# A change to a kernel

A Trainium2 kernel in raw Bass. Each change is traced through the code before it is run; then its result is given, and at the end why.

## The inputs

From the reference program:

~~~python
kernel_name = 'mk_metaformer_d1_conv_nchw512_r4_9f839a'
_drawn_inputs = setup_inputs
def setup_inputs(seed: int=0):
    np.random.seed(seed)
    _w = jnp.asarray
    def _rec_inputs():
        import jax
        import jax.numpy as jnp
        _gk = jax.random.key(seed)
        x = -0.0003957 + 1 * jax.random.normal(jax.random.fold_in(_gk, 1), (8, 128, 56, 56), jnp.float32)
        return x
    x = _rec_inputs()
    def _L0_conv_setup():
        import jax, jax.numpy as jnp
        import numpy as np
        KSZ = 7
        HEADS = 16
        DIM = 128
        key = jax.random.key(seed)
        k0, k1, k2, k3 = jax.random.split(key, 4)
        B, C, H, W = (8, DIM, 56, 56)
        x = jax.random.normal(k0, (B, C, H, W), jnp.float32)
        qkv_w = jax.random.normal(k1, (3 * C, C), jnp.float32) * 0.02
        rpb = jax.random.normal(k2, (HEADS, 2 * KSZ - 1, 2 * KSZ - 1), jnp.float32) * 0.02
        proj_w = jax.random.normal(k3, (C, C), jnp.float32) * 0.02
        proj_b = jnp.zeros((C,), jnp.float32)
        return {'x': x, 'qkv_w': qkv_w, 'rpb': rpb, 'proj_w': proj_w, 'proj_b': proj_b}
    _L0_conv_all = _L0_conv_setup()
    _L0_conv_in = {k: v for k, v in _L0_conv_all.items() if k in ('qkv_w', 'rpb', 'proj_w', 'proj_b')}
    del _L0_conv_all
    def _L0_ffn_setup():
        import jax, jax.numpy as jnp
        import numpy as np
        TOP_K = 2
        key = jax.random.key(seed)
        ks = jax.random.split(key, 6)
        B, T, C, E, H = (4, 1024, 128, 8, 512)
        x = jax.random.normal(ks[0], (B, T, C), dtype=jnp.float32)
        W_router = jax.random.normal(ks[1], (C, E), dtype=jnp.float32) * 0.02
        W1 = jax.random.normal(ks[2], (E, C, H), dtype=jnp.float32) * 0.02
        b1 = jnp.zeros((E, H), dtype=jnp.float32)
        W2 = jax.random.normal(ks[3], (E, H, C), dtype=jnp.float32) * 0.02
        b2 = jnp.zeros((E, C), dtype=jnp.float32)
        return {'x': x, 'W_router': W_router, 'W1': W1, 'b1': b1, 'W2': W2, 'b2': b2}
    _L0_ffn_all = _L0_ffn_setup()
    _L0_ffn_in = {k: v for k, v in _L0_ffn_all.items() if k in ('W_router', 'W1', 'b1', 'W2', 'b2')}
    del _L0_ffn_all
    return {'x': x, 'L0_conv_qkv_w': _L0_conv_in['qkv_w'], 'L0_conv_rpb': _L0_conv_in['rpb'], 'L0_conv_proj_w': _L0_conv_in['proj_w'], 'L0_conv_proj_b': _L0_conv_in['proj_b'], 'L0_ffn_W_router': _L0_ffn_in['W_router'], 'L0_ffn_W1': _L0_ffn_in['W1'], 'L0_ffn_b1': _L0_ffn_in['b1'], 'L0_ffn_W2': _L0_ffn_in['W2'], 'L0_ffn_b2': _L0_ffn_in['b2']}
def setup_inputs(seed=0):
    import zlib
    import numpy as np
    out = dict(_drawn_inputs(seed))
    spreads = {'L0_conv_proj_b': (0.0, 0.1), 'L0_ffn_b1': (0.0, 0.376), 'L0_ffn_b2': (0.0, 0.1)}
    factors = {'L0_conv_qkv_w': 5.569, 'L0_conv_rpb': 8.0, 'L0_conv_proj_w': 5.564}
    for name, (base, spread) in spreads.items():
        noise = np.random.default_rng([zlib.crc32(name.encode()), seed]).standard_normal(out[name].shape)
        drawn = base * np.exp(spread * noise) if base else spread * noise
        out[name] = jnp.asarray(drawn.astype(out[name].dtype))
    for name, factor in factors.items():
        out[name] = (out[name] * factor).astype(out[name].dtype)
    return out
~~~

## The kernel

This version passes the check below. Parts that the changes do not touch are left out, as marked.

~~~python
from contextlib import ExitStack
import numpy as np
import concourse.bass as bass
from concourse import mybir
FP32 = mybir.dt.float32
BF16 = mybir.dt.bfloat16
FP16 = mybir.dt.float16
I32 = mybir.dt.int32
U32 = mybir.dt.uint32
ALU = mybir.AluOpType
ACT = mybir.ActivationFunctionType
AX = mybir.AxisListType
C, H, W = 128, 56, 56
HEADS, HD, KSZ = 16, 8, 7
IMG = H * W
TS = 4
KW = TS + KSZ - 1
NKEY = KW * KW
NQ = TS * TS
STRIP = TS * W
PAIR = 2 * STRIP
NSTRIP = H // TS
NPAIR = NSTRIP // 2
NTILE = W // TS
UNITS = NTILE // 2
UPP = 2 * UNITS
# ... lines 27 to 30 left out
VW = 2 * 64 + 1
E, FF = 8, 512
T = 512
TOK = 448
QT = 4
FC = FF // 128
LAG = 3
UNROLL = 8
QRING = 4
MASKED = -1.0e30
TURN = 128 + NQ + 8 + 128
GRUN = (GW - 1) * PADW + GW
ROWW = 2 * 128 + 4
XR = 4
MR = 8
ZR = 8
TOKENS = 8 * IMG
NT = (2 * TOKENS - E) // T + E
DUMMY = NT - -(-2 * TOKENS // T)
NTHR = -(-TOKENS // T)
CAP = (NTHR + 1) * T
TAB = {}
TABW = 0
for name_, width_ in (("strict", HALF), ("order", E), ("caps", E), ("dest", 2 * QT), ("ndest", 4 * (E + DUMMY)), ("thr", NTHR),
                      ("tri", (E + 1) * E), ("iota", NT)):
    TAB[name_] = TABW
    TABW += width_
L_T, L_V, L_P, L_H, L_F = 3, 4, 5, 6, 7
RING = 4
HRING = 8
# ... lines 61 to 66 stand in the diff
    PAIRS = B * NPAIR
    CT = NTOK // TOK
    FIRST = LAG + 4
    assert (PAIRS - 1 - FIRST) % UNROLL == 0 and UNROLL % 2 == 0
    xv = x.rearrange("b c h w -> c b (h w)")
    ov = out.rearrange("b c h w -> c b (h w)")
    with ExitStack() as ctx:
        def sb(name, shape, dt=FP32):
            return ctx.enter_context(nc.sbuf_tensor(name, shape, dt))
        def ps(name, shape, dt=FP32):
            return ctx.enter_context(nc.psum_tensor(name, shape, dt))
        def sem(name):
            return ctx.enter_context(nc.semaphore(name))
        v_pix = nc.dram_tensor("v_pix", (B * IMG, VW), FP32, kind="Internal").ap()
        bias_rows = nc.dram_tensor("bias_rows", (3, 128, 3 * 4 * NKEY), FP32, kind="Internal").ap()
        x1 = nc.dram_tensor("x1", (C, NTOK), FP32, kind="Internal").ap()
        xrows = nc.dram_tensor("xrows", (E * CAP + DUMMY * T, ROWW // 2), I32, kind="Internal").ap()
        yrows = nc.dram_tensor("yrows", (2 * NTOK + (E + DUMMY) * T, C), FP32, kind="Internal").ap()
        pad_rows = nc.dram_tensor("pad_rows", (HEADS, PADW * PADW), FP32, kind="Internal").ap()
        cst_sb = sb("cst_sb", [128, TURN + 128])
        ident = cst_sb[:, 0:128]
        fold = cst_sb[:, 128:128 + NQ]
        own = cst_sb[:, 128 + NQ:128 + NQ + 8]
        avg = cst_sb[:, 128 + NQ + 8:TURN]
        proj_w_sb = sb("proj_w_sb", [C, C])
        proj_b_sb = sb("proj_b_sb", [C, 1])
        stage1 = sb("stage1", [128, E * FF])
        tab = sb("tab", [128, TABW])
        cap = sb("cap", [HALF, 2, E])
# ... lines 96 to 104 left out
        def early(c, n):
            return isinstance(c, int) and c < n
        sm = ExitStack()
        def asb(name, shape, dt=FP32):
            return sm.enter_context(nc.sbuf_tensor(name, shape, dt))
        qkv_w_sb = asb("qkv_w_sb", [C, 3 * C])
        bias = stage1[:, 0:3 * 3 * 4 * NKEY].rearrange("p (r c t k) -> p r c t k", r=3, c=3, t=2)
        near = asb("near", [128, 2, 3, 4, NKEY])
        kimg = asb("kimg", [C, 2, IMG], BF16)
        kimg_h, kimg_l = kimg[:, 0], kimg[:, 1].bitcast(FP16)
        qring = asb("qring", [C, QRING * 2 * STRIP])
        xin = asb("xin", [C, PAIR])
        xres = asb("xres", [C, 2, STRIP])
        qexp = held[:].rearrange("p (a s t h q) -> p a s t h q", a=2, s=2, t=NTILE, h=HEADS)
        none = asb("none", [128, C])
        lost = asb("lost", [128, 4 * (E + DUMMY), 2], I32)
        qexp_h = qexp.bitcast(BF16)[:, :, :, :, :, 1::2]
        qexp_l = qexp.bitcast(FP16)[:, :, :, :, :, 0::2]
        qring_h = qring[:].bitcast(BF16)
        qring_l = qring[:].bitcast(FP16)
        vwin = asb("vwin", [NKEY, 2, NTILE, VW])
        xc = asb("xc", [C, PAIR])
        sq = asb("sq", [C, PAIR])
        xn = asb("xn", [C, PAIR])
        ve = asb("ve", [HALF, 4])
        rstd = asb("rstd", [HALF, 4])
        wmask = asb("wmask", [128, 3, 3, NKEY])
        gath = asb("gath", [128, 2, GW * PADW])
        pad = asb("pad", [HEADS, PADW, PADW])
        vrow = asb("vrow", [HALF, NROW, VW])
        sc = asb("sc", [128, RING, 4, NKEY])
# ... lines 136 to 142 stand in the diff
        om = asb("om", [128, 2, UNITS, 4, 64])
        osb = asb("osb", [C, 2, STRIP])
        powc = asb("powc", [HALF, QT])
        eps = asb("eps", [HALF, 1])
        one = asb("one", [HALF, 1])
        xt = asb("xt", [C, 2, TOK])
        xtr = asb("xtr", [HALF, QT, C])
        wr_sb = asb("wr_sb", [C, E])
        wrm = asb("wrm", [C, E])
        strict_b = asb("strict_b", [128, HALF], BF16)
        ones_b = asb("ones_b", [128, HALF], BF16)
        bns = asb("bns", [HALF, QT, 6])
        mv = asb("mv", [HALF, QT, 2])
        ve2 = asb("ve2", [HALF, QT])
        rs = asb("rs", [HALF, 2, QT])
        nm = asb("nm", [HALF, QT])
        nmr = asb("nmr", [HALF, 2, QT])
        lg = asb("lg", [HALF, QT, E])
        top = asb("top", [HALF, QT, 8])
        at = asb("at", [HALF, QT, 8], U32)
        atf = asb("atf", [HALF, QT, 2])
        hot = asb("hot", [HALF, 2, 2, QT, E], BF16)
        hots = asb("hots", [HALF, 2, QT, E], BF16)
        gap = asb("gap", [HALF, QT])
        gapr = asb("gapr", [HALF, QT])
        eg = asb("eg", [HALF, QT])
        eg1 = asb("eg1", [HALF, QT])
        prod = asb("prod", [HALF, 2, QT, E])
        idxf = asb("idxf", [HALF, 2, QT])
        idx = asb("idx", [HALF, 2, 2, QT], U32)
        xnf = asb("xnf", [HALF, QT, C])
        destf = asb("destf", [HALF, 2 * QT], I32)
        ahead = asb("ahead", [HALF, 2 * QT], I32)
        rows = asb("rows", [HALF, 2, 2, QT, ROWW // 2])
        rowsb = rows[:].bitcast(BF16)
        om_h = om[:].bitcast(BF16)[:, :, :, :, 1::2]
        rowsi = rows[:].bitcast(I32)
# ... lines 180 to 193 stand in the diff
        s = {n: sem(n) for n in names}
        with nc.Block() as block:
            def pairs(eng, body):
                for I in range(LAG):
                    body(I, None, I % 2)
                for I in range(LAG, FIRST):
                    body(I, I - LAG, (I - LAG) % 2)
                with eng.Fori(FIRST, PAIRS - UNROLL, UNROLL) as I:
                    for r in range(UNROLL):
                        body(I + r, I + r - LAG, (FIRST + r - LAG) % 2)
                body(PAIRS - 1, PAIRS - 1 - LAG, (PAIRS - 1 - LAG) % 2)
                for J in range(PAIRS - LAG, PAIRS):
                    body(None, J, J % 2)
            def ring(m, par):
                assert 2 * UPP % RING == 0
                return (UPP * par + m) % RING
            def back(J, m, par, d):
                return (J, m - d, par) if m >= d else (J - 1, m - d + UPP, 1 - par)
            SUBTRACTED = ()
            def subtracted(m):
                return m in SUBTRACTED
            def reached(J, m, d):
                return m >= d or not (isinstance(J, int) and J == 0)
            FOLD, EVICT, PROJECT = UNITS - 1 + L_F, UNITS + L_F, UNITS + L_F + 1
            def strip_ends(J, m, par, d):
                if (m - d) % UNITS or not reached(J, m, d):
                    return None
                Jp, mp, _ = back(J, m, par, d)
                return Jp, mp // UNITS
            def within(value, low, high):
                if isinstance(value, int):
# ... lines 225 to 237 left out
            def _(sp):
# ... lines 239 to 244 left out
                def load_x(I):
                    b = I // NPAIR
                    src = bass.AP(x.tensor, b * (C * IMG) + (I % NPAIR) * PAIR, [[IMG, C], [1, PAIR]])
                    if not (isinstance(I, int) and I == 0):
# ... lines 249 to 254 left out
                def spread_q(J, par):
                    sp.wait_ge(s["q_out"], J + 1)
                    if isinstance(J, int) and J < 2:
                        sp.wait_ge(s["zeroed"], par + 1)
                    else:
                        sp.wait_ge(s["s_done"], UPP * (J - 1))
                    for h in range(HEADS):
                        sp.dma_start(qexp[h * HD:(h + 1) * HD, par, :, :, h, :].rearrange("p s t q -> p (s t) q"),
                                     qring[h * HD:(h + 1) * HD, bass.ds((J % QRING) * PAIR, PAIR)]
                                     .rearrange("p (t q) -> p t q", q=NQ)).then_inc(s[f"q_exp{par}"], 16)
                def windows(J, st, tail):
                    sp.wait_ge(s["v_store"], V_DMAS * (PAIRS if tail else J + 2))
                    if not (isinstance(J, int) and J == 0):
                        sp.wait_ge(s["av_done"], UPP * J - UPP + UNITS * (st + 1))
                    at = ((J // NPAIR) * IMG + krow(J, st) * W) * VW
                    for kr in range(KW):
                        src = bass.AP(v_pix.tensor, at + (kr * W + 1) * VW, [[VW, KW], [TS * VW, NTILE - 2], [1, VW]])
                        sp.dma_start(vwin[kr * KW:(kr + 1) * KW, st, 1:NTILE - 1], src).then_inc(s[f"v_in{st}"], 16)
                    for t, c0 in ((0, 0), (NTILE - 1, W - KW)):
                        src = bass.AP(v_pix.tensor, at + c0 * VW, [[W * VW, KW], [VW, KW], [1, VW]])
                        sp.dma_start(vwin[:, st, t], src).then_inc(s[f"v_in{st}"], 16)
                def load_res(J, st):
                    b = J // NPAIR
                    if not (isinstance(J, int) and J == 0):
# ... lines 279 to 289 left out
                def body(I, J, par):
# ... lines 291 to 294 left out
                    fetch = I is not None and not (isinstance(I, int) and I == PAIRS - 1)
# ... lines 296 to 305 left out
                    more = not (isinstance(J, int) and J == PAIRS - 1)
# ... lines 307 to 323 left out
                    if isinstance(J, int) and J == 0:
# ... lines 325 to 329 left out
                def put_null(at_, k):
                    to = xrows[at_, :].rearrange("(g p) w -> p g w", p=128)
                    sp.dma_start(to[:, :, 0:C], none[:].bitcast(I32).unsqueeze(1).to_broadcast([128, 4, C])).then_inc(s["null_in"], 16)
# ... lines 333 to 340 left out
                sp.wait_ge(s["s_done"], UPP * PAIRS)
# ... lines 342 to 350 left out
            def _(pe):
# ... lines 352 to 359 left out
                def turn():
                    pe.wait_ge(s["gath_in"], 16 * HEADS)
                    for blk in range(2):
                        mm = pe.matmul(bank[4 + blk][:, 0:GRUN], cst_sb[:, TURN:TURN + 128], gath[:, blk, 0:GRUN],
                                       start=True, stop=True)
                    mm.then_inc(s["turned"], 1)
                def a_mean(I):
                    pe.wait_ge(s["x_in"], 16 * I + 16)
                    if not (isinstance(I, int) and I == 0):
                        pe.wait_ge(s["v_out"], I)
                    pe.matmul(ps_a[:, 0:PAIR], avg, xin[:], start=True, stop=True).then_inc(s["mean_done"], 1)
                def a_var(I):
                    pe.wait_ge(s["sq_done"], I + 1)
                    for n in range(4):
                        mm = pe.matmul(ps_a[0:HALF, n:n + 1], sq[:, n * HALF:(n + 1) * HALF], avg[:, 0:1],
                                       start=True, stop=True)
                    mm.then_inc(s["var_done"], 1)
                def a_spread(I):
# ... lines 378 to 380 left out
                    for n in range(4):
                        mm = pe.matmul(ps_a[:, n * HALF:(n + 1) * HALF], rstd[:, n:n + 1].to_broadcast([HALF, 128]),
                                       ident[0:HALF, 0:HALF], start=True, stop=True)
                    mm.then_inc(s["spread_done"], 1)
# ... lines 385 to 390 left out
                def a_v(I):
                    pe.wait_ge(s["k_out"], I + 1)
                    for n in range(NROW):
                        mm = pe.matmul(ps_a[0:HALF, n * C:(n + 1) * C], xn[:, n * HALF:(n + 1) * HALF],
                                       qkv_w_sb[:, 2 * C:3 * C], start=True, stop=True)
                    mm.then_inc(s["v_done"], 1)
# ... lines 397 to 400 left out
                def scores(J, m, par):
# ... lines 402 to 404 left out
                    if m >= 2 or not (isinstance(J, int) and J == 0):
                        pe.wait_ge(s["max_done"], UPP * J + m - 1)
                    base = krow(J, st) * W
                    for t in range(2):
                        tile = 2 * u + t
                        k0 = min(max(TS * tile - 3, 0), W - KW)
                        k_h, k_l = (bass.AP(half.tensor, half.offset + base + k0, [list(half.ap[0]), [W, KW], [1, KW]])
                                    for half in (kimg_h, kimg_l))
                        for blk in range(2):
                            q_h, q_l = (half[:, par, st, tile, 8 * blk:8 * blk + 8, :].rearrange("p h q -> p (h q)")
                                        for half in (qexp_h, qexp_l))
                            for n, (a_, b_) in enumerate(((q_h, k_h), (q_h, k_l), (q_l, k_h))):
                                mm = pe.matmul(ps_s[m % 2][:, 2 * t + blk, :], a_, b_, start=n == 0, stop=n == 2)
                    mm.then_inc(s["s_done"], 1)
                def transposes(J, m, par):
                    n = UPP * J + m
                    pe.wait_ge(s["exp_done"], n + 1)
                    if not (isinstance(n, int) and n < 2):
                        pe.wait_ge(s["th_done"], n - 1)
                    for k in range(4):
                        mm = pe.transpose(ps_t[m % 2][0:NKEY, k * 128:(k + 1) * 128], pr[:, ring(m, par), k, :], ident)
                    mm.then_inc(s["t_done"], 1)
                def weigh(J, m, par):
                    n = UPP * J + m
                    st, u = divmod(m, UNITS)
                    pe.wait_ge(s["th_done"], n + 1)
                    if u == 0:
                        pe.wait_ge(s[f"v_in{st}"], WIN_DMAS * J + WIN_DMAS)
                    if not (isinstance(n, int) and n < 2):
# ... lines 434 to 440 stand in the diff
                    pe.wait_ge(s["oml_done"], UPP * J + UNITS * (st + 1))
                    if not (isinstance(J, int) and J == 0 and st == 0):
                        pe.wait_ge(s["proj_out"], 2 * J + st)
                    if st == 0 and not early(J, 2):
                        pe.wait_ge(s["r_cap"], J)
                    for t in range(NTILE):
                        for n, part in enumerate((om_h, oml)):
                            mm = pe.matmul(ps_o[:, t * NQ:(t + 1) * NQ],
                                           part[:, st, t // 2, 2 * (t % 2):2 * (t % 2) + 2, :].rearrange("p b c -> p (b c)"),
                                           fold_b[:], start=n == 0, stop=n == 1)
                    mm.then_inc(s["o_done"], 1)
                def r_turn(Q, par):
                    pe.wait_ge(s[f"r_x{par}"], 16 * (Q // 2) + 16)
                    pe.wait_ge(s["ve_done"], min(Q + LAG + 3, PAIRS) if isinstance(Q, int) else Q + LAG + 3)
                    if not early(Q, 1):
                        pe.wait_ge(s["r_lg"], Q)
                    for n in range(QT):
                        mm = pe.transpose(ps_a[0:HALF, n * C:(n + 1) * C], xt[:, par, n * HALF:(n + 1) * HALF], ident)
                    mm.then_inc(s["r_t"], 1)
                def r_logits(Q, par):
                    pe.wait_ge(s["r_turned"], Q + 1)
                    for n in range(QT):
                        mm = pe.matmul(ps_a[0:HALF, n * E:(n + 1) * E], xt[:, par, n * HALF:(n + 1) * HALF], wrm[:],
                                       start=True, stop=True)
                    mm.then_inc(s["r_logit"], 1)
                def r_positions(Q, par):
                    pe.wait_ge(s["r_hots"], Q + 1)
                    pe.wait_ge(s["r_cap"], Q + 1)
                    pe.wait_ge(s["proj_out"], min(2 * Q + 4, 2 * PAIRS) if isinstance(Q, int) else 2 * Q + 4)
                    n = (QT + 1) * E
                    ps_pos = bank[6][:, STRIP:STRIP + n]
                    pe.matmul(ps_pos[0:HALF, 0:n], ident[0:HALF, 0:HALF],
                              cap[:, par].unsqueeze(1).to_broadcast([HALF, QT + 1, E]), start=True, stop=False)
                    h = hots[:, par].rearrange("p n e -> p (n e)")
                    pe.matmul(ps_pos[0:HALF, 0:QT * E], strict_b[0:HALF, :], h, start=False, stop=False)
                    for d in range(1, QT + 1):
                        mm = pe.matmul(ps_pos[0:HALF, d * E:n], ones_b[0:HALF, :], h[:, 0:n - d * E],
                                       start=False, stop=d == QT)
                    mm.then_inc(s["r_pos"], 1)
                R_STEPS = {4: r_turn, 5: r_logits, 10: r_positions}
                A_STEPS = {1: a_mean, 3: a_var, 8: a_spread, 9: a_q, 10: a_k, 12: a_v}
                def body(I, J, par):
                    if J is not None:
                        pe.wait_ge(s["k_out"], J + 2 if not isinstance(J, int) else min(J + 2, PAIRS))
                    for m in range(UPP):
                        st, u = divmod(m, UNITS)
                        if J is not None:
                            scores(J, m, par)
                            for d, step in ((L_T, transposes), (L_V, weigh)):
                                if reached(J, m, d):
                                    step(*back(J, m, par, d))
# ... lines 492 to 495 left out
                        if J is None and I == LAG - 1 and m == UPP - 1:
# ... lines 497 to 502 left out
                for m in range(L_F + 2):
                    for d, step in ((L_T, transposes), (L_V, weigh)):
                        if m < d:
                            step(*back(PAIRS, m, PAIRS % 2, d))
# ... lines 507 to 513 left out
            def _(v):
# ... lines 515 to 522 left out
                for i in range(2):
                    v.tensor_copy(ps_own[i], own.unsqueeze(1).to_broadcast([128, 4, 8]))
# ... lines 525 to 536 left out
                def a_norm(I):
                    v.wait_ge(s["spread_done"], I + 1)
                    v.tensor_tensor(xn[:], xc[:], ps_a[:, 0:PAIR], ALU.mult).then_inc(s["xn_done"], 1)
                def a_q_l(I):
                    v.wait_ge(s["q_h"], I + 1)
                    for st in range(2):
                        hi, lo = (bass.AP(half.tensor, half.offset + 2 * ((I % QRING) * PAIR + st * STRIP) + odd,
                                          [list(half.ap[0]), [2 * TS, TS], [2 * NQ, NTILE], [2, TS]])
                                  for half, odd in ((qring_h, 1), (qring_l, 0)))
                        i = v.tensor_tensor(out=lo, in0=ps_a[:, st * STRIP:(st + 1) * STRIP]
                                                   .rearrange("p (r t c) -> p r t c", r=TS, c=TS),
                                                   in1=hi, op=ALU.subtract)
                    i.then_inc(s["q_out"], 1)
                def a_k_l(I):
                    v.wait_ge(s["k_h"], I + 1)
                    at_ = bass.ds(within(I % NPAIR, 0, NPAIR - 1) * PAIR, PAIR)
                    v.tensor_tensor(kimg_l[:, at_], ps_a[:, 0:PAIR], kimg_h[:, at_], ALU.subtract).then_inc(s["k_out"], 1)
                def add_bias(J, m, par):
                    st, u = divmod(m, UNITS)
                    n = UPP * J + m
                    v.wait_ge(s["s_done"], n + 1)
                    if reached(J, m, RING):
                        v.wait_ge(s["exp_done"], n - RING + 1)
                    ct = 0 if u == 0 else (2 if u == UNITS - 1 else 1)
                    if u == 0:
                        v.wait_ge(s[f"near_in{st}"], 16 * J + 16)
                    v.nop(nofuse=True)
                    for k in range(4):
                        i = v.tensor_tensor_reduce(out=sc[:, ring(m, par), k, :], in0=ps_s[m % 2][:, k, :], in1=near[:, st, ct, k, :],
# ... lines 566 to 584 stand in the diff
                    st, u = divmod(m, UNITS)
# ... lines 586 to 597 stand in the diff
                    at = xres[:, st, :]
                    v.scalar_tensor_tensor(out=at, in0=ps_o, scalar=proj_b_sb[:, 0:1], in1=at,
                                           op0=ALU.add, op1=ALU.add).then_inc(s["proj_out"], 1)
                def moments(c, par):
                    v.wait_ge(s["r_turned"], c + 1)
                    for n in range(QT):
                        v.bn_stats(bns[:, n], xtr[:, n])
                def spreads(c, par):
                    v.drain()
                    for n in range(QT):
                        i = v.bn_aggr(mv[:, n], bns[:, n])
                    i.then_inc(s["r_stat"], 1)
                def choose(c, par):
                    v.wait_ge(s["r_logit"], c + 1)
                    v.tensor_copy(lg[:].rearrange("p n e -> p (n e)"), ps_a[0:HALF, 0:QT * E]).then_inc(s["r_lg"], 1)
                def rank(c, par):
                    v.drain()
                    for n in range(QT):
                        v.max(top[:, n], lg[:, n])
                    v.drain()
                    for n in range(QT):
                        i = v.max_index(at[:, n], top[:, n], lg[:, n])
                    i.then_inc(s["r_top"], 1)
                    v.tensor_tensor(gap[:], top[:, :, 1], top[:, :, 0], ALU.subtract).then_inc(s["r_gap"], 1)
                def pick_two(c, par):
                    v.wait_ge(s["r_top"], c + 1)
                    v.tensor_copy(atf[:], at[:, :, 0:2]).then_inc(s["r_atf"], 1)
                    v.wait_ge(s["r_atf"], c + 1)
                    v.tensor_tensor(hot[:, par], tcol("order", E, HALF).unsqueeze(1).unsqueeze(1).to_broadcast([HALF, 2, QT, E]),
                                    atf[:].rearrange("p n j -> p j n").unsqueeze(3).to_broadcast([HALF, 2, QT, E]),
# ... lines 628 to 630 left out
                def true_gap(c, par):
                    v.wait_ge(s["r_pow"], c + 1)
                    v.wait_ge(s["r_gap"], c + 1)
                    v.tensor_tensor(gapr[:], gap[:], rs[:, par], ALU.mult).then_inc(s["r_gapr"], 1)
                def places(c, par):
                    v.wait_ge(s["r_pos"], c + 1)
                    v.tensor_tensor(prod[:], hot[:, par], bank[6][0:HALF, STRIP:STRIP + QT * E].rearrange("p (n e) -> p n e", e=E)
                                    .unsqueeze(1).to_broadcast([HALF, 2, QT, E]), ALU.mult).then_inc(s["r_prod"], 1)
                    v.tensor_copy(cap[:, 1 - par], bank[6][0:HALF, STRIP + QT * E:STRIP + (QT + 1) * E]).then_inc(s["r_cap"], 1)
# ... lines 640 to 645 left out
                def shares(c, par):
                    if not early(c, 2):
                        v.wait_ge(s[f"r_sc{par}"], 16 * 8 * (c // 2))
                    v.wait_ge(s["r_eg"], 2 * c + 2)
                    v.reciprocal(rows[:, par, 0, :, C:C + 1], eg1[:].unsqueeze(2)).then_inc(s["r_share"], 1)
                    v.wait_ge(s["r_share"], c + 1)
                    v.tensor_tensor(rows[:, par, 1, :, C:C + 1], rows[:, par, 0, :, C:C + 1], eg[:].unsqueeze(2),
                                    ALU.mult).then_inc(s["r_gate"], 1)
                R_STEPS = {5: (moments,), 6: (spreads, choose), 7: (rank,), 9: (pick_two,), 11: (true_gap, places), 13: (shares,)}
                def bias_tables():
                    v.wait_ge(s["turned"], 1)
                    v.wait_ge(s["win_in"], 16 * 8)
                    for rt in range(3):
                        for ct in range(3):
                            for t in range(2):
                                tt = (0 if t == 0 else 1, 1, 1 if t == 0 else 2)[ct]
                                for blk in range(2):
                                    o_r, o_c = 6 - 3 * rt, 6 - 3 * tt
                                    i = v.tensor_tensor(
                                        bias[:, rt, ct, t, blk * NKEY:(blk + 1) * NKEY].rearrange("p (a b) -> p a b", b=KW),
                                        bank[4 + blk][:, 0:GW * PADW].rearrange("p (a b) -> p a b", b=PADW)[:, o_r:o_r + KW, o_c:o_c + KW],
                                        wmask[:, rt, tt].rearrange("p (a b) -> p a b", b=KW), ALU.add)
                            i.then_inc(s["bias_done"], 1)
                def body(I, J, par):
                    for m in range(UPP):
                        st, u = divmod(m, UNITS)
                        if J is not None:
                            if isinstance(J, int) and J == 0 and m == 0:
                                bias_tables()
                                v.wait_ge(s["bias_done"], 9)
# ... lines 676 to 683 stand in the diff
                            A_STEPS[m](I)
                        if J is not None and not early(J, 2) and m in R_STEPS:
                            for step in R_STEPS[m]:
                                step(J - 2, par)
                        if J is not None and strip_ends(J, m, par, PROJECT):
                            add_res(*strip_ends(J, m, par, PROJECT))
                        if I is not None and m in LATE_STEPS:
                            LATE_STEPS[m](I)
                LATE_STEPS = {9: a_q_l, 10: a_k_l}
# ... lines 693 to 700 stand in the diff
                    if strip_ends(PAIRS, m, PAIRS % 2, PROJECT):
                        add_res(*strip_ends(PAIRS, m, PAIRS % 2, PROJECT))
                for Q in (PAIRS - 2, PAIRS - 1):
                    for m in sorted(R_STEPS):
                        for work in R_STEPS[m]:
                            work(Q, Q % 2)
                spare = near[0:1].rearrange("p a b c k -> p (a b c k)")
                ind, inds = (spare[:, k * NT * E:(k + 1) * NT * E].rearrange("p (n e) -> p n e", e=E) for k in range(2))
                rest = spare[:, 2 * NT * E:]
                more = rest[:, 0:E * NTHR].rearrange("p (e n) -> p e n", e=E)
                rest = rest[:, E * NTHR:]
                cumw = rest[:, 0:(E + 1) * E].rearrange("p (a b) -> p a b", b=E)
                rest = rest[:, (E + 1) * E:]
                cnt, ntile, step, cum = rest[:, 0:E], rest[:, E:2 * E], rest[:, 2 * E:3 * E], rest[:, 3 * E:4 * E + 1]
                ef, bf = rest[:, 4 * E + 1:4 * E + 1 + NT], rest[:, 4 * E + 1 + NT:4 * E + 1 + 2 * NT]
                def tables():
                    v.wait_ge(s["r_cap"], PAIRS + 1)
                    v.tensor_copy(n_tab[:], cap[0:1, 0]).then_inc(s["t_ready"], 1)
                    v.tensor_tensor(cnt, cap[0:1, 0], tcol("caps", E, 1), ALU.subtract)
                    v.drain()
                    v.tensor_tensor(more, cnt.unsqueeze(2).to_broadcast([1, E, NTHR]),
                                    tcol("thr", NTHR, 1).unsqueeze(1).to_broadcast([1, E, NTHR]), ALU.is_gt)
                    v.drain()
                    v.tensor_reduce(ntile, more, AX.X, ALU.add)
                    v.drain()
                    v.tensor_tensor(cumw, tcol("tri", (E + 1) * E, 1).rearrange("p (a b) -> p a b", b=E),
                                    ntile.unsqueeze(1).to_broadcast([1, E + 1, E]), ALU.mult)
                    v.tensor_scalar(step, ntile, -float(T), float(CAP), ALU.mult, ALU.add)
# ... lines 729 to 731 left out
                    v.tensor_tensor(ind, tcol("iota", NT, 1).unsqueeze(2).to_broadcast([1, NT, E]),
                                    cum[:, 1:E + 1].unsqueeze(1).to_broadcast([1, NT, E]), ALU.is_ge)
                    v.drain()
                    v.tensor_tensor(inds, ind, step.unsqueeze(1).to_broadcast([1, NT, E]), ALU.mult)
# ... lines 736 to 740 left out
                    v.scalar_tensor_tensor(out=b_tab[:], in0=tcol("iota", NT, 1), scalar=float(T), in1=bf,
                                           op0=ALU.mult, op1=ALU.add).then_inc(s["t_ready"], 1)
# ... lines 743 to 750 left out
            def _(g):
# ... lines 752 to 758 left out
                g.tensor_copy(lost[:, :, 1:2], tcol("ndest", 4 * (E + DUMMY)).unsqueeze(2)).then_inc(s["null_done"], 1)
# ... lines 760 to 768 left out
                for blk in range(2):
                    for h in range(8):
                        run = GRUN
                        src = bass.AP(pad_rows.tensor, (8 * blk + h) * PADW * PADW, [[PADW, TS], [1, TS], [1, run]])
                        g.dma_start(gath[h * NQ:(h + 1) * NQ, blk, 0:run], src).then_inc(s["gath_in"], 16)
                def root(c, par):
# ... lines 775 to 777 left out
                    g.tensor_tensor(nmr[:, par], nm[:], rs[:, par], ALU.mult).then_inc(s["r_nmr"], 1)
# ... lines 779 to 790 left out
                def split_rows(c, par):
# ... lines 792 to 795 left out
                    g.tensor_tensor(rows[:, par, :, :, C + 1:C + 2].bitcast(I32),
                                    destf[:].rearrange("p (j n) -> p j n", j=2).unsqueeze(3),
                                    ahead[:].rearrange("p (j n) -> p j n", j=2).unsqueeze(3), ALU.add).then_inc(s["r_dest"], 1)
# ... lines 799 to 806 left out
                def subtract(J, m, par):
                    g.wait_ge(s["max_done"], UPP * J + m + 1)
                    g.tensor_tensor(sc[:, ring(m, par)], sc[:, ring(m, par)],
                                    nmx[:, ring(m, par)].unsqueeze(2).to_broadcast([128, 4, NKEY]),
                                    ALU.add).then_inc(s["sub_done"], 1)
                def split_l(J, m, par):
                    n = UPP * J + m
                    st, u = divmod(m, UNITS)
                    g.wait_ge(s["om_done"], n + 1)
                    g.tensor_tensor(oml[:, st, u], om[:, st, u], om_h[:, st, u], ALU.subtract).then_inc(s["oml_done"], 1)
                def body(I, J, par):
                    for m in range(UPP):
                        if J is not None:
                            if subtracted(m):
                                subtract(J, m, par)
                            if reached(J, m, L_H):
                                split_l(*back(J, m, par, L_H))
# ... lines 824 to 833 left out
                for m in range(L_H):
                    split_l(*back(PAIRS, m, PAIRS % 2, L_H))
# ... lines 836 to 850 left out
            def _(a):
                a.wait_ge(s["w_in"], 48)
                a.activation(qkv_w_sb[:, 0:C], qkv_w_sb[:, 0:C], ACT.Copy, scale=float(HD) ** -0.5).then_inc(s["w_scaled"], 1)
# ... lines 854 to 856 left out
                def a_q(I, par):
                    a.wait_ge(s["q_done"], I + 1)
                    if not (isinstance(I, int) and I < QRING):
# ... lines 860 to 866 left out
                def a_k(I):
                    a.wait_ge(s["k_done"], I + 1)
                    at = within(I % NPAIR, 0, NPAIR - 1) * PAIR
                    a.activation(kimg_h[:, bass.ds(at, PAIR)], ps_a[:, 0:PAIR], ACT.Copy).then_inc(s["k_h"], 1)
                def a_v(I):
                    a.wait_ge(s["v_done"], I + 1)
                    if isinstance(I, int) and I == 0:
# ... lines 874 to 876 left out
                    for blk in range(2):
                        i = a.activation(vrow[:, :, 65 * blk:65 * blk + 64],
                                         ps_a[0:HALF, :].rearrange("p (n c) -> p n c", n=NROW)[:, :, 64 * blk:64 * blk + 64],
                                         ACT.Copy)
                    i.then_inc(s["v_out"], 1)
                def near_bias(J, st):
                    if early(J, 1):
                        a.wait_ge(s["bias_out"], 48)
                    else:
                        a.wait_ge(s["max_done"], UPP * J - UPP + UNITS * (st + 1))
# ... lines 887 to 889 left out
                def exps(J, m, par):
                    n = UPP * J + m
                    if subtracted(m):
                        a.wait_ge(s["sub_done"], len(SUBTRACTED) * J + SUBTRACTED.index(m) + 1)
                    else:
                        a.wait_ge(s["max_done"], n + 1)
                    if reached(J, m, RING):
                        a.wait_ge(s["t_done"], n - RING + 1)
# ... lines 898 to 903 left out
                    i.then_inc(s["exp_done"], 1)
                def t_evict(J, m, par):
                    n = UPP * J + m
                    a.wait_ge(s["t_done"], n + 1)
                    if not (isinstance(n, int) and n < 2):
                        a.wait_ge(s["av_done"], n - 1)
                    i = a.activation(pt[:, m % 2].rearrange("p a q -> p (a q)"), ps_t[m % 2][0:NKEY, :], ACT.Copy)
                    i.then_inc(s["th_done"], 1)
                def o_evict(J, st):
                    a.wait_ge(s["o_done"], 2 * J + st + 1)
                    if not (isinstance(J, int) and J == 0):
# ... lines 915 to 951 left out
                def body(I, J, par):
                    for m in range(UPP):
# ... lines 954 to 959 left out
                        if J is not None and m == UNITS and not (isinstance(J, int) and J == PAIRS - 1):
                            near_bias(J + 1, 0)
                        if J is not None:
                            if reached(J, m, L_T):
                                t_evict(*back(J, m, par, L_T))
# ... lines 965 to 976 left out
                for m in range(L_F + 2):
                    if m < L_T:
                        t_evict(*back(PAIRS, m, PAIRS % 2, L_T))
                    if m == L_T:
                        a.wait_ge(s["w1_in"], 16)
                        a.wait_ge(s["s_done"], UPP * PAIRS)
# ... lines 983 to 1020 left out
        with nc.Block() as block:
# ... lines 1022 to 1035 left out
            def _(sp):
# ... lines 1037 to 1052 left out
                def bring_x1(i, r):
                    trips = NT // MR - 1
                    if isinstance(i, int):
# ... lines 1056 to 1080 left out
            def _(pe):
# ... lines 1082 to 1084 left out
                ps_h = bank[0:4]
                ps_y = bank[4:6]
                def first(i, r, e):
                    pe.wait_ge(s[f"m_x{r % XR}"], 16 * (i // XR) + 16)
                    for f in range(FC):
# ... lines 1090 to 1092 left out
                        for n, (a_, part) in enumerate(((w1h, 0), (w1h, 1), (w1l, 0))):
                            mm = pe.matmul(ps_h[f][:, :], a_[:, w], xT[:, r % XR, part, :], start=n == 0, stop=n == 2)
                        mm.then_inc(s["m_hpre"], 1)
                def second(i, r, e):
# ... lines 1097 to 1099 left out
                    for f in range(FC):
# ... lines 1101 to 1103 left out
                        for g in range(4):
                            tok = slice(g * 128, (g + 1) * 128)
                            for n, (a_, b_) in enumerate(((hh, w2h), (hh, w2l), (hl, w2h))):
                                mm = pe.matmul(o[:, g * C:(g + 1) * C], a_[:, slot, tok], b_[:, w], start=f == 0 and g == 0 and n == 0,
                                               stop=f == FC - 1 and g == 3 and n == 2)
                    mm.then_inc(s["m_y"], 1)
# ... lines 1110 to 1118 left out
                def turn_out(c, r):
# ... lines 1120 to 1123 left out
                    for n in range(QT):
                        mm = pe.transpose(bank[6 + par][:, n * HALF:(n + 1) * HALF], ys[:, par, n, :], ident[0:HALF, 0:HALF])
                    mm.then_inc(s["z_t"], 1)
                out_tiles(pe, turn_out)
            @block.vector
            def _(v):
                ps_y = bank[4:6]
# ... lines 1131 to 1140 left out
                def gated(i, r, e):
                    v.wait_ge(s["m_y"], i + 1)
                    y = ps_y[r % 2].rearrange("p (g c) -> p g c", c=C)
                    v.tensor_tensor(y, y, b2b[:, bass.ds(e * C, C)].unsqueeze(1).to_broadcast([128, 4, C]), ALU.add)\
# ... lines 1145 to 1149 left out
                    v.tensor_tensor(ye[:, r % XR], y,
                                    meta[:, r, :, 0:1].to_broadcast([128, 4, C]), ALU.mult).then_inc(s["m_ye"], 1)
# ... lines 1152 to 1166 left out
                def add_x1(c, r):
# ... lines 1168 to 1173 left out
                    v.tensor_tensor(oo[:, par].rearrange("c (p n) -> c n p", n=QT),
                                    bank[6 + par][:, 0:TOK].rearrange("c (n p) -> c n p", n=QT),
# ... lines 1176 to 1192 left out
            def _(a):
                a.wait_ge(s["w_small"], 16)
                ps_h = bank[0:4]
# ... lines 1196 to 1273 left out
~~~

## The check

Each version is built for the chip and then run in the instruction-level simulator with its race detector on. The run must end, and the outputs must be finite and agree with the reference within bounds. A version can fail by a data race, a semaphore race, a deadlock, NaN or inf, wrong values, a read of memory that it has not written, or a refusal by the build. The simulator fills memory that was never written with NaN and refuses most reads of bytes that still belong to an earlier tile.

## Change 1, to the kernel above

~~~diff
--- before.py
+++ after.py
@@ -61,6 +61,7 @@
 V_DMAS = 16
 NROW = PAIR // HALF
 WIN_DMAS = 16 * (KW + 2)
+AVW = 66
 def build(nc, x, qkv_w_t, rpb, proj_w_t, proj_b, w_router, w1, b1, w2, b2, cst, win, cst2, out):
     B = x.shape[0]
     NTOK = B * IMG
@@ -136,7 +137,6 @@
         pr = asb("pr", [128, RING, 4, NKEY])
         nmx = asb("nmx", [128, RING, 4])
         pt = asb("pt", [NKEY, 2, 4, 128])
-        rec = asb("rec", [128, 4])
         orec = asb("orec", [128, 4, 8])
         fold_b = asb("fold_b", [128, NQ], BF16)
         oml = asb("oml", [128, 2, UNITS, 4, 64], FP16)
@@ -180,14 +180,15 @@
         bank = [ps(f"bank{i}", [128, 512]) for i in range(8)]
         ps_s = [bank[i][:, 0:4 * NKEY].rearrange("p (a k) -> p a k", a=4) for i in (0, 1)]
         ps_t = [bank[i] for i in (2, 3)]
-        ps_av = [bank[i][:, 0:4 * 65].rearrange("p (a k) -> p a k", a=4) for i in (4, 5)]
+        ps_val = [bank[i][:, 0:4 * AVW].rearrange("p (a k) -> p a k", a=4)[:, :, 0:64] for i in (4, 5)]
+        ps_sum = [bank[i][:, 64:64 + 2 * 2 * AVW].rearrange("p (t c) -> p t c", t=2)[:, :, 0:2] for i in (4, 5)]
         ps_own = [bank[i][:, 320:352].rearrange("p (k h) -> p k h", k=4) for i in (4, 5)]
         ps_o = bank[6][:, 0:STRIP]
         ps_a = bank[7]
         names = """w_in w_scaled w1_in cst_in rpb_in pad_out gath_in turned win_in bias_done zeroed pad_zero
             x_in mean_done xc_done sq_done sub_done th_done oml_done
             var_done ve_done root_done spread_done xn_done q_done q_h q_out k_done k_h k_out v_done v_out v_store q_exp0 q_exp1
-            v_in0 v_in1 s_done max_done exp_done t_done av_done rec_done orec_done om_done
+            v_in0 v_in1 s_done max_done exp_done t_done av_done orec_done om_done
             o_done o_out proj_done proj_out bias_out near_in0 near_in1 xres_in0 xres_in1 x1_store0 x1_store1
             c_small r_small r_wrm r_const r_first r_x0 r_x1 r_t r_turned r_logit r_stat r_ve r_pow r_nmr r_lg r_top r_atf r_hot r_hots
             r_gap r_gapr r_eg r_share r_gate r_pos r_prod r_idxf r_idx r_cap r_xn r_hi r_lo r_dest r_both r_sc0 r_sc1 w2_in split_h split1 split2 t_ready null_done null_in""".split()
@@ -434,7 +435,8 @@
                         pe.wait_ge(s["om_done"], n - 1)
                     for t in range(2):
                         for blk in range(2):
-                            mm = pe.matmul(ps_av[m % 2][:, 2 * t + blk, :], pt[:, m % 2, 2 * t + blk, :],
+                            at = (2 * t + blk) * AVW - blk
+                            mm = pe.matmul(bank[4 + m % 2][:, at:at + 65], pt[:, m % 2, 2 * t + blk, :],
                                            vwin[:, st, 2 * u + t, 64 * blk:64 * blk + 65], start=True, stop=True)
                     mm.then_inc(s["av_done"], 1)
                 def fold_heads(J, st):
@@ -566,19 +568,13 @@
                                                    scale=-1.0, scalar=-MASKED * 1e8, op0=ALU.add, op1=ALU.min,
                                                    accum_out=nmx[:, ring(m, par), k:k + 1])
                     i.then_inc(s["max_done"], 1)
-                def sums(J, m, par):
+                def own_head(J, m, par):
                     n = UPP * J + m
                     v.wait_ge(s["av_done"], n + 1)
-                    both = bank[4 + m % 2][:, 64:64 + 2 * 130].rearrange("p (t c) -> p t c", t=2)
-                    if not (isinstance(n, int) and n < 1):
-                        v.wait_ge(s["orec_done"], n)
-                    v.reciprocal(rec[:].rearrange("p (t b) -> p t b", t=2), both[:, :, 0:2]).then_inc(s["rec_done"], 1)
-                def own_head(J, m, par):
-                    n = UPP * J + m
-                    v.wait_ge(s["rec_done"], n + 1)
                     if not (isinstance(n, int) and n < 1):
                         v.wait_ge(s["om_done"], n)
-                    v.tensor_tensor(orec[:], ps_own[m % 2], rec[:].unsqueeze(2).to_broadcast([128, 4, 8]), ALU.mult)\
+                    v.tensor_tensor(orec[:].rearrange("p (t b) h -> p t b h", t=2), ps_own[m % 2].rearrange("p (t b) h -> p t b h", t=2),
+                                    ps_sum[m % 2].unsqueeze(3).to_broadcast([128, 2, 2, 8]), ALU.divide)\
                         .then_inc(s["orec_done"], 1)
                 def pick(J, m, par):
                     n = UPP * J + m
@@ -586,12 +582,9 @@
                     v.wait_ge(s["orec_done"], n + 1)
                     if u == 0 and not (isinstance(J, int) and J == 0):
                         v.wait_ge(s["o_done"], 2 * J + st - 1)
-                    for blk in range(2):
-                        i = v.tensor_tensor(
-                            om[:, st, u, blk::2, :].rearrange("p t (h d) -> p t h d", d=HD),
-                            ps_av[m % 2][:, blk::2, blk:blk + 64].rearrange("p t (h d) -> p t h d", d=HD),
-                            orec[:, blk::2, :].unsqueeze(3).to_broadcast([128, 2, 8, HD]), ALU.mult)
-                    i.then_inc(s["om_done"], 1)
+                    v.tensor_tensor(om[:, st, u].rearrange("p a (h d) -> p a h d", d=HD),
+                                    ps_val[m % 2].rearrange("p a (h d) -> p a h d", d=HD),
+                                    orec[:].unsqueeze(3).to_broadcast([128, 4, 8, HD]), ALU.mult).then_inc(s["om_done"], 1)
                 def add_res(J, st):
                     v.wait_ge(s["proj_done"], 2 * J + st + 1)
                     v.wait_ge(s[f"xres_in{st}"], 16 * J + 16)
@@ -676,8 +669,6 @@
                             old = back(J, m, par, L_P) if reached(J, m, L_P) else None
                             add_bias(J, m, par)
                             if old:
-                                sums(*old)
-                            if old:
                                 own_head(*old)
                                 pick(*old)
                         if I is not None and m in A_STEPS:
@@ -693,8 +684,6 @@
                 A_STEPS = {1: a_center, 3: a_guess, 8: a_norm}
                 pairs(v, body)
                 for m in range(L_F + 2):
-                    if m < L_P:
-                        sums(*back(PAIRS, m, PAIRS % 2, L_P))
                     if m < L_P:
                         own_head(*back(PAIRS, m, PAIRS % 2, L_P))
                         pick(*back(PAIRS, m, PAIRS % 2, L_P))
~~~

### Trace

1. Hunks in order.
 - `AVW = 66`: new constant, the column pitch of one value block.
 - `rec` is dropped: a [128, 4] SBUF buffer of 16 bytes per partition.
 - `ps_av` is replaced by `ps_val` and `ps_sum`, both views of banks 4 and 5. `ps_own` stays at columns 320:352 of the same banks.
 - `rec_done` leaves the list of semaphores.
 - `weigh` writes `bank[4 + m % 2][:, at:at + 65]` with `at = (2 * t + blk) * AVW - blk`.
 - `sums` is dropped. `own_head` waits on `av_done` itself and divides `ps_own` by `ps_sum` into `orec`.
 - `pick` becomes one multiply in place of two.
 - Two calls of `sums` go, one in `body` and one in the tail loop.

2. Columns written by `weigh`. `VW = 2 * 64 + 1`, and the two slices `64 * blk:64 * blk + 65` of `vwin` share column 64, whose product is the row sum.
 - t=0, blk=0: at = 0, so values land in 0..63 and the sum in 64.
 - t=0, blk=1: at = 66 - 1 = 65, so the sum lands in 65 and values in 66..129.
 - t=1, blk=0: at = 132, values 132..195, sum 196.
 - t=1, blk=1: at = 198 - 1 = 197, sum 197, values 198..261.
 No two ranges overlap. The last column, 261, lies below 320, so `ps_own` keeps its data.

3. Columns read. `ps_val` takes [0:264] as four blocks of 66 and keeps 0:64 of each: 0..63, 66..129, 132..195, 198..261. These are exactly the values. `ps_sum` takes 64:328, pitch 132, first two of each: 64, 65, 196, 197. These are exactly the sums. Columns 130 and 131 are not written by `weigh`, and neither view reads them. The slice 64:328 reaches into `ps_own`'s columns, but only as a bound; the kept columns stop at 197. The indices close.

4. Do four `start=True` matmuls in one bank damage one another or `ps_own`? The Trainium skill's PSUM page says that such a matmul clears written bits over the bank and not data. Each product here is a single overwriting matmul, so nothing accumulates that could be lost. `ps_own`, written by `v.tensor_copy(ps_own[i], ...)`, keeps its values.

5. Semaphores, with UPP = 14.
 - Trip n=0: `own_head` waits `av_done` >= 1, writes `orec` and raises `orec_done` to 1. `pick` waits `orec_done` >= 1 and raises `om_done` to 1.
 - Trip n=1: `own_head` waits `av_done` >= 2 and `om_done` >= 1, so `pick` of trip 0 has finished with `orec` before it is overwritten.
 - Middle trip n=20 (J=1, m=6, bank 4): `weigh` waits `om_done` >= 19, so `pick` of trip 18, the last reader of bank 4, is complete. That `pick` waited for `orec_done` >= 19, so `own_head` of trip 18 had also finished reading the bank.
 - Last trip, n = 14 * PAIRS - 1: the tail loop still calls `own_head` and `pick` for every m < L_P, so all increments occur.
 The removed wait on `orec_done` in `sums` guarded only `rec`, which is gone. `rec_done` had its increment in `sums` and its wait in `own_head`; both are removed. The left-out lines cannot be searched for another use of these names.

6. Can the PE write a bank while VectorE reads it? Trip n uses bank 4 + m % 2, and 14 is even, so parity carries across pairs. `weigh` of n+1 goes to the other bank, and n+2 waits `om_done` >= n+1. The wait `pe.wait_ge(s["om_done"], n - 1)` closes this.

7. Shapes. `orec` viewed as [128, 2, 2, 8] matches `ps_own` viewed the same way, and `ps_sum` with `unsqueeze(3)` broadcasts [128, 2, 2, 1] to [128, 2, 2, 8]. Index 2t+b is the order in which `weigh` numbers its blocks. In `pick`, `om[:, st, u]` becomes [128, 4, 8, 8], `ps_val` has the same shape with steps 66, 8, 1, and `orec` is broadcast over the last dim. The output's element order equals that of the two old strided multiplies.

8. Memory of each operand.
 - `pick`: `ps_val` is PSUM, `orec` and `om` are SBUF, so there is one PSUM input.
 - `own_head` before: `ps_own` in PSUM and `rec` in SBUF, again one.
 - `own_head` after: `in0` is `ps_own[m % 2]`, a slice of `bank[4 + m % 2]`, and `in1` is `ps_sum[m % 2]`, a slice of the same bank. Both are full tensor inputs; the broadcast `in1` is not a [P, 1] pointer scalar.

9. Is that operand pair legal? The Trainium skill's PSUM page says that a VectorE instruction may take at most one tensor input from PSUM, and that with two trn2 reads the second as zeros without reporting an error. The exceptions listed are pointer scalars and match-value pairs; a `tensor_tensor` divide is neither. The other printed VectorE instructions show no second PSUM input: `add_bias` pairs `ps_s` with `near`, `a_norm` pairs `xc` with `ps_a`, `places` pairs `hot` with bank 6.

10. Consequence. The removed `rec` was the step that brought the sums into SBUF; without it the instruction breaks an operand rule on every trip, whatever the schedule. A build that checks the rule refuses the kernel at this instruction. If it were let through and modelled as the chip behaves, the divisor would be 0. `ps_own` divided by zero then gives inf where it is nonzero and NaN where it is zero, starting with trip 0, and this would flow through `orec` into `om`. If neither build nor simulator models the rule, steps 2 to 7 show that the values would be right.

11. `ALU.divide` as such: the Trainium skill's VectorE page names hardware divide ALU operations under the reciprocal, but does not say whether `tensor_tensor` accepts the op. It adds a little doubt in the same direction.

12. Weighing. Columns, shapes, semaphores and bank turns all close. One fault stands, certain on every schedule: two PSUM tensor inputs in `own_head`'s divide. A refusal at the build would meet it first; inf or NaN is the second possibility, and a pass needs the rule to go unchecked. The forecast is a refusal by the build.

Verdict before the run: the build refuses it (chance of passing: 17 in 100).

### Result

The version was refused by the build.

~~~text
AssertionError: tensor_tensor: in0 and in1 cannot both be in PSUM; an instruction reads at most one non-scalar input from PSUM (copy one to SBUF first)
  line 685, in _: pairs(v, body)
  line 201, in pairs: body(I, I - LAG, (I - LAG) % 2)
  line 672, in body: own_head(*old)
  line 576, in own_head: v.tensor_tensor(orec[:].rearrange("p (t b) h -> p t b h", t=2), ps_own[m % 2].rearrange("p (t b) h -> p t b h", t=2),
~~~

## Trying a fix

Steps 8 and 9 found it: the message's `in0` and `in1` are `ps_own[m % 2]` and `ps_sum[m % 2]`. One operand must come from SBUF. `ps_own` only copies the constant `own`, already in `cst_sb`, so reading `own` directly keeps the single divide.

~~~diff
--- before.py
+++ after.py
@@ -574,5 +574,5 @@
                     if not (isinstance(n, int) and n < 1):
                         v.wait_ge(s["om_done"], n)
-                    v.tensor_tensor(orec[:].rearrange("p (t b) h -> p t b h", t=2), ps_own[m % 2].rearrange("p (t b) h -> p t b h", t=2),
+                    v.tensor_tensor(orec[:].rearrange("p (t b) h -> p t b h", t=2), own.unsqueeze(1).unsqueeze(1).to_broadcast([128, 2, 2, 8]),
                                     ps_sum[m % 2].unsqueeze(3).to_broadcast([128, 2, 2, 8]), ALU.divide)\
                         .then_inc(s["orec_done"], 1)
~~~

With `own` in SBUF, only `ps_sum` remains in PSUM, and the broadcast gives the same values and shape [128, 2, 2, 8]. The same engine already reads `own` before the loop, and `ident` in the same tensor stays live, so no new wait should be needed. The setup copies into `ps_own` stay harmless. The main risk is that the build refuses `ALU.divide` in `tensor_tensor`, which the first refusal may have hidden. A pass is likely. Chance of passing: 84 in 100.

The patched version was refused by the build.

~~~text
DOES NOT COMPILE: (TensorTensor: I-14281)Source Kernel "kernel:"File "kernel.py",line 576 [INTERNAL_ERROR] [NCC_IXCG966] Instruction engine check failed (DVE)
 6# 0x000055CDE306559B in bin/walrus_driver
[cut]
~~~

### A second try, on top of the first

The first fault is gone: the message about `in0` and `in1` no longer appears, so the patch to `own` cured it, but a fault behind it now shows. The back end refuses the `TensorTensor` at line 576, the divide in `own_head`, with "Instruction engine check failed (DVE)"; the trace is cut. Its shapes are ordinary and only `ps_sum` lies in PSUM. What sets it apart from the kernel's other `tensor_tensor` calls is `ALU.divide`, which the change brought in, so the op is the likely cause. A repair has to form the quotient otherwise: `reciprocal` of `ps_sum` into SBUF, then `ALU.mult` with `ps_own`, the pair that passed before. The multiply reads `rec` from the instruction just before it, so a wait or an explicit drain must stand between the two, and `rec_done` returns for that wait. The `AVW` layout and the single multiply in `pick` stay.

~~~diff
--- before.py
+++ after.py
@@ -138,4 +138,5 @@
         nmx = asb("nmx", [128, RING, 4])
         pt = asb("pt", [NKEY, 2, 4, 128])
+        rec = asb("rec", [128, 4])
         orec = asb("orec", [128, 4, 8])
         fold_b = asb("fold_b", [128, NQ], BF16)
@@ -189,5 +190,5 @@
             x_in mean_done xc_done sq_done sub_done th_done oml_done
             var_done ve_done root_done spread_done xn_done q_done q_h q_out k_done k_h k_out v_done v_out v_store q_exp0 q_exp1
-            v_in0 v_in1 s_done max_done exp_done t_done av_done orec_done om_done
+            v_in0 v_in1 s_done max_done exp_done t_done av_done rec_done orec_done om_done
             o_done o_out proj_done proj_out bias_out near_in0 near_in1 xres_in0 xres_in1 x1_store0 x1_store1
             c_small r_small r_wrm r_const r_first r_x0 r_x1 r_t r_turned r_logit r_stat r_ve r_pow r_nmr r_lg r_top r_atf r_hot r_hots
@@ -574,6 +575,7 @@
                     if not (isinstance(n, int) and n < 1):
                         v.wait_ge(s["om_done"], n)
-                    v.tensor_tensor(orec[:].rearrange("p (t b) h -> p t b h", t=2), own.unsqueeze(1).unsqueeze(1).to_broadcast([128, 2, 2, 8]),
-                                    ps_sum[m % 2].unsqueeze(3).to_broadcast([128, 2, 2, 8]), ALU.divide)\
+                    v.reciprocal(rec[:].rearrange("p (t b) -> p t b", t=2), ps_sum[m % 2]).then_inc(s["rec_done"], 1)
+                    v.wait_ge(s["rec_done"], n + 1)
+                    v.tensor_tensor(orec[:], ps_own[m % 2], rec[:].unsqueeze(2).to_broadcast([128, 4, 8]), ALU.mult)\
                         .then_inc(s["orec_done"], 1)
                 def pick(J, m, par):
~~~

Both instructions are forms the passing kernel used. Trip n raises `rec_done` to n + 1 and waits for it. The `om_done` wait for n, behind which lies `orec_done` n, keeps `rec` from being overwritten while trip n - 1 reads it. The buffer and semaphore return to totals that fitted. The remaining risk is the merged `pick`, whose four-dimensional `ps_val` operand has not yet been shown to pass the back end; steps 3 and 7 support it. A pass is expected. Chance of passing: 92 in 100.

The patched version passed the check.

The patch cures the fault for the check, though the patched version was not run on a chip. It gives up the single divide and the removal of `rec` and `rec_done`; the added wait, or an explicit drain in its place, is needed. The `AVW` layout, the merged `pick` and the dropped `orec_done` wait of `sums` pass. That `ALU.divide` caused the second refusal is likely, not isolated: `in0` and the operand shapes changed too. The comparison with the kernel's other `tensor_tensor` calls covers only the printed lines.

## Why change 1 failed

The Trainium skill's PSUM page allows a VectorE instruction one tensor input from PSUM at most. A broadcast over several free dimensions is still a tensor input and not a pointer scalar. Before the change, `sums` kept to the limit: it brought the reciprocals of the sums into SBUF.

The runs showed a second fault behind the first. With one operand in SBUF, the back end still refused the divide. The rule that the runs support is that a VectorE `tensor_tensor` may not use `ALU.divide` in this build; the message does not name the op, so this is the likely reading. The reciprocal and multiply also protected the lines from this, since they form the quotient without that op.

On a chip. The build refuses this version, so no program exists and nothing reaches a chip.

The trace in hindsight. The forecast was right. Steps 8 and 9 decided it and hold. Recounted, the column starts 0, 65, 132 and 197, the sums at 64, 65, 196 and 197, and the last column 261 below 320 all hold. The patched version keeps that layout, the single multiply in `pick` and the `om_done` wait in `weigh`, which supports steps 2 to 4, step 6 and the `pick` part of step 7. It also runs without the `orec_done` wait that `sums` held, even with `rec` back, so the `om_done` wait is enough there. The chain without `rec_done` in step 5 and the values of the divide in step 7 were never simulated.

Step 10 left open whether the build tests the rule; the message settles that it does. The doubt of step 11 deserved more weight: the first try met a second refusal at the divide, most likely for its op. Step 12 counted one fault, where the runs showed two refusals. Step 5 left its search of the omitted lines open. The pass says nothing of other uses of `rec` or `rec_done` there, since both names are back.

To carry over. When a change fuses VectorE instructions and drops an SBUF intermediate, list the memory of each tensor input of the fused instruction: at most one may be in PSUM, and a broadcast over several free dimensions still counts as a tensor. Then ask separately whether the engine's instruction accepts the new ALU op, because the first refusal can hide a second one.
